# A change to a kernel

A Trainium2 kernel in raw Bass. Each change is traced through the code before it is run; then its result is given, and at the end why.

## The inputs

From the reference program:

~~~python
kernel_name = 'mk_gnn_ffn_d4_gnn_r8_af9ec4'
~~~

The reference program's inputs, by name, type and shape:

~~~text
x: float32 [384, 512]
src: int32 [6144]
dst: int32 [6144]
L0_gnn_Wv: float32 [512, 512]
L0_gnn_bv: float32 [512]
L0_gnn_Ww: float32 [1024, 1024]
L0_gnn_bw: float32 [1024]
L0_gnn_Wa: float32 [128, 1]
L0_gnn_ba: float32 [1]
L0_gnn_gamma: float32 [512]
L0_gnn_beta: float32 [512]
L1_gnn_W0: float32 [512, 512]
L1_gnn_b0: float32 [512]
L1_gnn_W1: float32 [512, 512]
L1_gnn_b1: float32 [512]
L1_gnn_W2: float32 [512, 512]
L1_gnn_b2: float32 [512]
L1_gnn_gn_weight: float32 [512]
L1_gnn_gn_bias: float32 [512]
L1_gnn_gn_mean_scale: float32 [512]
L1_ffn_w_up: float32 [256, 512]
L1_ffn_w_down: float32 [512, 256]
L2_gnn_W: float32 [512, 512]
L2_gnn_b: float32 [512]
L2_ffn_w_gating: float32 [512, 6]
L2_ffn_gamma: float32 [512]
L2_ffn_w1: float32 [6, 512, 256]
L2_ffn_w2: float32 [6, 256, 512]
L3_gnn_W_self: float32 [512, 512]
L3_gnn_W_neigh: float32 [512, 512]
L3_gnn_bias: float32 [512]
L3_gnn_gamma: float32 [512]
L3_gnn_beta: float32 [512]
L3_ffn_gate_w: float32 [64, 512]
L3_ffn_gate_b: float32 [64]
L3_ffn_w1: float32 [64, 512, 256]
L3_ffn_w3: float32 [64, 512, 256]
L3_ffn_w2: float32 [64, 256, 512]
~~~

## The kernel

This version passes the check below. Parts that the changes do not touch are left out, as marked.

~~~python
from contextlib import ExitStack
import concourse.bass as bass
from concourse import mybir
N = 384
D = 512
E = 6144
P = 128
NT = N // P
KD = D // P
ET = E // P
H = 8
HD = D // H
# ... lines 13 to 21 left out
NEG = -3.0e38
NEG_FLOOR = -1.0e37
ROUND = 1.5 * 2.0 ** 23
# ... lines 25 to 30 stand in the diff
TOK = 512
CAP = 64
NOV = 8
# ... lines 34 to 40 left out
f16 = mybir.dt.float16
# ... lines 42 to 50 left out
def build(nc, a, out):
    ctx = ExitStack()
    with ctx:
        def sb(name, cols, dt=f32):
            return ctx.enter_context(nc.sbuf_tensor(name, [P, cols], dt))
        sems = {}
        def S(name):
            if name not in sems:
                sems[name] = ctx.enter_context(nc.semaphore(name))
            return sems[name]
        tab_src = nc.dram_tensor("tab_src", (N, ROW), f32, kind="Internal").ap()
        tab_dst = nc.dram_tensor("tab_dst", (N, ROW), f32, kind="Internal").ap()
        score = nc.dram_tensor("score", (N * N, H), f32, kind="Internal").ap()
        tok_tab = nc.dram_tensor("tok_tab", (TOK, D), f32, kind="Internal").ap()
        slot_tab = nc.dram_tensor("slot_tab", (N * E3, 4), i32, kind="Internal").ap()
        pick_out = nc.dram_tensor("pick_out", (N * K3, D), f32, kind="Internal").ap()
        R1 = sb("R1", 18432)
        R2 = sb("R2", 18688)
        WK = R1[:, 15360:18432]
        x_s = sb("x_s", NT * D)
        late = [sb(f"late{j}", n) for j, n in enumerate((3328, 3200, 3072))]
        cnt_s, cntI_s, wq = late[0][:, 0:NT * N], late[0][:, NT * N:2 * NT * N], late[0][:, 2304:3328].bitcast(bf16)
        rows, dinv_bc, rdeg_bc, w_e = (late[1][:, a_:b_] for a_, b_ in ((0, 2048), (2048, 2432), (2432, 2816), (2816, 3200)))
        xn_s, xT_s = late[2][:, 0:NT * D], late[2][:, NT * D:NT * D + KD * N]
# ... lines 75 to 92 stand in the diff
        rec = sb("rec", NT * K3 * 4, i32)
        sm = sb("sm", 1536)
        smi = sb("smi", 32, u32)
        x3 = x_s[:, :].rearrange("p (t d) -> p t d", t=NT)
        xn3 = xn_s[:, :].rearrange("p (t d) -> p t d", t=NT)
        xT = xT_s[:, :].rearrange("p (k n) -> p k n", k=KD)
# ... lines 99 to 113 stand in the diff
        ga = [r1(10240 + ROW * j, ROW) for j in range(7)] + [R2[:, 12288 + ROW * j:12288 + ROW * j + ROW] for j in range(6)]
        gd = [r1(ROW * j, ROW) for j in range(NGD)]
        mt = [r1(3072 * j, 3072).rearrange("p (n h) -> p n h", h=H) for j in range(NT)]
# ... lines 117 to 130 left out
        V = [R2[:, o:o + H * HV].rearrange("p (h c) -> p h c", c=HV) for o in (B0, B0 + H * HV, B0 + 5120)]
# ... lines 132 to 148 left out
        xg = [R2[:, D * j:D * j + D] for j in range(NXG)]
        xeT = [R2[:, 2048 + D * j:2048 + D * j + D].rearrange("p (k n) -> p k n", k=KD) for j in range(2)]
# ... lines 151 to 159 left out
        b2r, b3r, g3r, be3r = (rows[:, D * j:D * j + D] for j in range(4))
# ... lines 161 to 169 left out
        wg_s = sb("wg_s", KD * E2)
        wg = wg_s[:, :].rearrange("p (k n) -> p k n", k=KD)
        iota_m = sb("iota_m", N, f16)
        tok_w = sb("tok_w", NT * E3 * 4, bf16)
        tok_w4 = tok_w[:, :].rearrange("p (t e c) -> p t e c", t=NT, e=E3)
        over_tw = sb("over_tw", NT * NOV * 4, bf16)
        over_tw4 = over_tw[:, :].rearrange("p (t e c) -> p t e c", t=NT, e=NOV)
        slot_tok = sb("slot_tok", NTILE, i32)
        slot_f = sb("slot_f", 2 * NTILE)
        place1_s = sb("place1", NT * E3)
        place1 = place1_s[:, :].rearrange("p (t e) -> p t e", t=NT)
        over_place = sb("over_place", NT * NOV)
        over_place3 = over_place[:, :].rearrange("p (t e) -> p t e", t=NT)
        over_id = sb("over_id", NOV, i32)
        load_s = sb("load_s", E3)
        tri8 = sb("tri8", G3 * G3)
# ... lines 186 to 194 left out
        pb = [ctx.enter_context(nc.psum_tensor(f"bank{j}", [P, 512], f32)) for j in range(8)]
# ... lines 196 to 205 left out
        def V_(name, n):
            if name not in small:
                small[name] = sm[:, used[0]:used[0] + n]
                used[0] += n
                assert used[0] <= 1536
            return small[name]
# ... lines 212 to 214 left out
        def rest(eng, one_expert, before=None, after=None):
# ... lines 216 to 227 left out
        def _(sp):
            sp.dma_start(x3, xin.rearrange(tiles, p=P)).then_inc(S("x_loaded"), 16)
            sp.dma_start(src_i, srcd.rearrange("(p t) -> p t", p=P)).then_inc(S("edges_loaded"), 16)
            sp.dma_start(dst_i, dstd.rearrange("(p t) -> p t", p=P)).then_inc(S("edges_loaded"), 16)
# ... lines 232 to 237 left out
            for t in range(NT):
                sp.wait_ge(S("src_rows_ready"), 2 * t + 2)
                sp.dma_start(tab_src[P * t:P * t + P, :], ab[t]).then_inc(S("src_rows_stored"), 16)
# ... lines 241 to 246 stand in the diff
            sp.dma_start(wu.rearrange("p (k n) -> p k n", k=KD), a["L1_wu"].rearrange(chunks, p=P)).then_inc(S("bit_w_loaded"), 16)
            sp.dma_start(wd.rearrange("p (k n) -> p k n", k=2), a["L1_wd"].rearrange(chunks, p=P)).then_inc(S("bit_w_loaded"), 16)
            sp.wait_ge(S("consts_ready"), 1)
            spare = tok_tab[0:2 * P, :].rearrange("(p c) (j d) -> p c j d", c=2, d=P)[:, 1]
            sp.dma_start(spare, ident[:, None, :].to_broadcast([P, D // P, P])).then_inc(S("tokens_stored"), 16)
            sp.wait_ge(S("no_token_ready"), 5)
            slots = slot_tab.rearrange("(s p e) c -> s p (e c)", s=NT, p=P)
# ... lines 254 to 261 stand in the diff
            for i in range(1, NT):
                sp.dma_start(mt[i], score[N * P * i:N * P * (i + 1), :].rearrange("(p n) h -> p n h", p=P)).then_inc(S(f"read_back{i}"), 16)
            for j, name in enumerate(("L2_b", "L3_bias", "L3_gamma", "L3_beta")):
                sp.dma_start(rows[:, D * j:D * j + D], a[name].partition_broadcast(P)).then_inc(S("rows_loaded"), 16)
# ... lines 266 to 300 left out
            for e in range(E3, E3 + NOV):
                over_e = sp.value_load(over_id[0:1, e - E3:e - E3 + 1], min_val=0, max_val=E3 - 1)
                sp.wait_ge(S("y_psum"), tile_of(e - NWB) + 1)
                sp.dma_start(wbuf[e % NWB], a["L3_w"][bass.ds(over_e, 1)].rearrange("e p n -> p (e n)")).then_inc(S(f"expert_w{e % NWB}"), 16)
            def load_rest(sp, s, e, nth_):
                sp.wait_ge(S("rest_turn"), nth_)
                sp.dma_start(rest_rec[:, :], slot_tab.rearrange("(s p e) c -> s p e c", s=NT, p=P)[s, :, bass.ds(e, 1), :]).then_inc(S("rest_loaded"), 16)
                sp.dma_start(wbuf[0], a["L3_w"][bass.ds(e, 1)].rearrange("e p n -> p (e n)")).then_inc(S("rest_loaded"), 16)
# ... lines 309 to 314 left out
        def _(pool):
            done = [0]
            def step(ins):
                done[0] += 1
                ins.then_inc(S("pool_step"), 1)
                pool.wait_ge(S("pool_step"), done[0])
            imprecise = dict(allow_small_or_imprecise_dtypes=True)
            step(pool.memset(ident[:, :], 0.0))
# ... lines 323 to 330 stand in the diff
            step(pool.tensor_copy(onesb[:, :], ones[:, :]))
            step(pool.iota(iota_h[:, :], pattern=[[1, N]], base=0, channel_multiplier=0, **imprecise))
            step(pool.iota(iota64[:, :], pattern=[[1, E3]], base=0, channel_multiplier=0, **imprecise))
            step(pool.iota(fall48[:, :], pattern=[[0, 3], [-1, 16]], base=16, channel_multiplier=0, **imprecise))
            step(pool.memset(tri8[:, :], 1.0))
            t8 = tri8[:, :].rearrange("p (g m) -> p g m", g=G3)
            step(pool.affine_select(out=t8, in_=t8, compare_op=ALU.is_gt, fill=0.0, base=0,
                                    pattern=[[1, G3], [-1, G3]], channel_multiplier=0))
# ... lines 339 to 341 left out
            step(pool.memset(rec[:, :], 0))
            step(pool.iota(iota_m[:, 0:P], pattern=[[2, P]], base=-TOK, channel_multiplier=0, **imprecise))
            step(pool.iota(iota_m[:, P:N], pattern=[[1, N - P]], base=-2 * P, channel_multiplier=0, **imprecise))
            for table, n in ((tok_w4, E3), (over_tw4, NOV)):
                step(pool.iota(table[:, 0, :, 0], pattern=[[0, n]], base=-TOK, channel_multiplier=2, **imprecise))
                step(pool.iota(table[:, 1:NT, :, 0], pattern=[[P, NT - 1], [0, n]], base=-2 * P, channel_multiplier=1, **imprecise))
            step(pool.memset(V_("zero", 1), 0.0))
            step(pool.memset(V_("minus_round", 1), -ROUND))
            step(pool.memset(V_("plus_round", 1), ROUND))
            step(pool.iota(rec4[:, 0, :, 0], pattern=[[0, K3]], base=0, channel_multiplier=2))
            step(pool.iota(rec4[:, 1:NT, :, 0], pattern=[[P, NT - 1], [0, K3]], base=2 * P, channel_multiplier=1))
            pool.iota(rec4[:, :, :, 1], pattern=[[P * K3, NT], [1, K3]], base=0, channel_multiplier=K3).then_inc(S("consts_ready"), 1)
            pool.memset(ga[NGF - 1], NEG).then_inc(S("no_token_ready"), 1)
            pool.wait_ge(S("no_token_ready"), 5)
            fill = score.rearrange("n h -> (n h)").rearrange("(q p c) -> q p c", p=P, c=1024)
            for q in range(9):
                pool.dma_start(fill[q], ga[NGF - 1][:, 0:1024]).then_inc(S("score_filled"), 16)
            pool.wait_ge(S("edge_idx_ready"), 1)
            pool.wait_ge(S("src_rows_stored"), 16 * NT)
            def gather_src(t):
                j = t % NGF
                if t == NGF - 1:
                    pool.wait_ge(S("score_filled"), 16 * 9)
# ... lines 365 to 371 stand in the diff
                    pool.wait_ge(S("rows_added"), t - NGD + 1)
                pool.indirect_dma_start(out=gd[j], out_offset=None, in_=tab_dst[:, :],
# ... lines 374 to 396 stand in the diff
                step(pool.memset(xg[j], 0.0))
            pool.wait_ge(S("tokens_stored"), 16 * (NT + 1))
            def gather_tokens(i):
# ... lines 400 to 406 left out
                pool.indirect_dma_start(out=xg[j], out_offset=None, in_=tok_tab[:, :],
                                        in_offset=bass.IndirectOffsetOnAxis(ap=slot_tok[:, i:i + 1], axis=0),
                                        bounds_check=TOK - 1, oob_is_err=False).then_inc(S(f"tokens_gathered{j}"), 16)
# ... lines 410 to 413 left out
            def scatter_records():
                pool.wait_ge(S("slots_filled"), 16 * NT)
                for t in range(NT):
                    pool.wait_ge(S("picks_ready"), t + 1)
                    for k in range(K3):
                        c = t * K3 + k
                        pool.indirect_dma_start(out=slot_tab[:, :], out_offset=bass.IndirectOffsetOnAxis(ap=pick_row[:, c:c + 1], axis=0),
                                                in_=rec4[:, t, k, :], in_offset=None, bounds_check=N * E3 - 1,
                                                oob_is_err=False).then_inc(S("slots_written"), 16)
# ... lines 423 to 425 left out
            def move_rest(pool, s, e, nth_):
                pool.wait_ge(S("rest_loaded"), nth_ * 32)
                hold(0)
                pool.indirect_dma_start(out=xg[0], out_offset=None, in_=tok_tab[:, :],
                                        in_offset=bass.IndirectOffsetOnAxis(ap=rest_rec[:, 0:1], axis=0),
                                        bounds_check=TOK - 1, oob_is_err=False).then_inc(S("rest_gathered"), 16)
# ... lines 432 to 435 left out
        def _(pe):
            def transposes(norm, t, src=xn3):
                pe.wait_ge(S("xn_ready"), nth(norm, t + 1))
                for k in range(KD):
                    last = pe.transpose(pb[t][:, P * k:P * k + P], src[:, t, P * k:P * k + P], ident[:, :])
# ... lines 441 to 446 left out
            def keep_busy(bank, products):
                for _ in range(products):
                    pe.matmul(pb[bank][:, :], onesb[:, :], identb[:, None, :].to_broadcast([P, D // P, P]), start=True, stop=True)
# ... lines 450 to 452 left out
            for t in range(NT):
# ... lines 454 to 456 left out
                for half in range(2):
                    if t:
                        pe.wait_ge(S("src_half_ready"), 2 * (t - 1) + half + 1)
                    project(t, 3 + half, xT, Ww[:, 0:4, D * half:D * half + D]).then_inc(S("src_rows_psum"), 1)
            pe.wait_ge(S("Ww_loaded_dst"), 32)
            for t in range(NT):
                for half in range(2):
# ... lines 464 to 482 stand in the diff
                        pe.wait_ge(S("Wv_loaded"), 64)
                    project(v, 3 + v, xT, Wv).then_inc(S("V_psum"), 1)
                pe.wait_ge(S("onehot_ready"), e + 1)
                for s in range(NT):
                    last = pe.matmul(pb[s][:, 0:N], oh[:, e % 2, 0, P * s:P * s + P], oh[:, e % 2, 1, :],
# ... lines 488 to 494 stand in the diff
            for s in range(NT):
                pe.matmul(pb[7][:, 0:N], ones[:, :], cnt[:, s, :], start=(s == 0), stop=(s == NT - 1))
            pe.wait_ge(S("bit_abs_ready"), 2)
            pe.matmul(pb[6][:, 8:10], ones[:, :], V_("wabs", 2), start=True, stop=True).then_inc(S("deg_neigh_psum"), 1)
            pe.wait_ge(S("V_ready"), NT)
            def transpose_scores(i, c):
                pe.wait_ge(S("shifted_ready"), NT * i + c + 1)
                for half in range(2):
# ... lines 503 to 505 left out
                    for j in range(4):
                        last = pe.transpose(pb[u % 2][:, P * j:P * j + P], mt[i][:, P * c:P * c + P, 4 * half + j], ident[:, :])
                    last.then_inc(S("scoresT_psum"), 1)
            def attend(i, c):
# ... lines 510 to 512 left out
                for h in range(H):
# ... lines 514 to 547 left out
            for t in range(NT):
                for k in range(KD):
                    pe.matmul(pb[3 + t][:, P * k:P * k + P], ident[:, :], x3[:, t, P * k:P * k + P], start=(k == 0), stop=False, skip_group_check=True)
            for k in range(KD):
                pe.wait_ge(S("hT_ready"), 2 * KD + k + 1)
                for t in range(NT):
                    last = pe.matmul(pb[3 + t][:, P * k:P * k + P], xT[:, k, P * t:P * t + P], ident[:, :], start=False, stop=True, skip_group_check=True)
# ... lines 555 to 557 left out
            for t in range(NT):
                pe.wait_ge(S("bitq_ready"), t + 1)
                for k in range(KD):
                    last = pe.transpose(pb[t][:, P * k:P * k + P], xn3[:, t, P * k:P * k + P], ident[:, :])
# ... lines 562 to 571 left out
            for t in range(NT):
                pe.wait_ge(S("bitq_ready"), NT + t + 1)
                for c in range(2):
                    last = pe.transpose(pb[t][:, P * c:P * c + P], hb[:, t, P * c:P * c + P], ident[:, :])
# ... lines 576 to 610 left out
            for t in range(NT):
                last = pe.transpose(pb[6][:, 400 + 8 * t:400 + 8 * t + E2], gT[0:E2, 0, P * t:P * t + P], ident[0:E2, 0:E2])
# ... lines 613 to 695 left out
            def find_part(i, lo, hi, o):
                for e, part in parts(i):
                    for t in range(NT):
                        last = pe.matmul(pb[6][part, o:o + hi - lo], slot_oh[i % NOH][:, t, part], tok_w4[:, t, e, lo:hi], start=(t == 0), stop=(t == NT - 1), tile_position=(0, part.start))
# ... lines 700 to 706 left out
            def transpose_tokens(i):
# ... lines 708 to 710 left out
                for k in range(KD):
                    last = pe.transpose(pb[3][:, P * k:P * k + P], xg[i % NXG][:, P * k:P * k + P], ident[:, :])
# ... lines 713 to 723 left out
            def transpose_hidden(i):
# ... lines 725 to 728 left out
                for c in range(2):
                    last = pe.transpose(pb[6][:, P * c:P * c + P], hmid[i % 2][:, P * c:P * c + P], ident[:, :])
# ... lines 731 to 789 left out
            def multiply_rest(pe, s, e, nth_):
                pe.wait_ge(S("rest_gathered"), nth_ * 16)
                for k in range(KD):
                    last = pe.transpose(pb[3][:, P * k:P * k + P], xg[0][:, P * k:P * k + P], ident[:, :])
# ... lines 794 to 799 left out
                for c in range(2):
                    last = pe.transpose(pb[6][:, P * c:P * c + P], hmid[0][:, P * c:P * c + P], ident[:, :])
# ... lines 802 to 813 left out
        def _(act_):
# ... lines 815 to 836 left out
            for t in range(NT):
                for half in range(2):
                    act_.wait_ge(S("src_rows_psum"), 2 * t + half + 1)
# ... lines 840 to 846 stand in the diff
                act_.wait_ge(S("scoresT_psum"), u + 1)
                act_.activation(pT[u], pb[u % 2][:, :], ACT.Exp).then_inc(S("probs_ready"), 1)
# ... lines 849 to 861 left out
            for l in range(3):
                act_.wait_ge(S("hw_psum"), NT * l + 2)
                act_.activation(xws[:, 1, :], pb[4][:, :], ACT.Copy, scale=V_("dinv", 3)[:, 1:2]).then_inc(S("hw1_ready"), 1)
                for k in range(KD):
                    act_.wait_ge(S("scaled_ready"), KD * l + k + 1)
                    act_.activation(gT[:, k, :], gT[:, k, :], ACT.Relu, bias=bcol[l][:, k:k + 1],
                                    accum_out=V_("gsum", 4)[:, k:k + 1]).then_inc(S("relu_ready"), 1)
                    act_.wait_ge(S("shift_ready"), KD * l + k + 1)
                    act_.activation(sq_scr[:, :], gT[:, k, :], ACT.Square, bias=V_("nshift", 4)[:, k:k + 1],
                                    accum_out=V_("gsq", 4)[:, k:k + 1]).then_inc(S("square_ready"), 1)
# ... lines 872 to 913 left out
            for t in range(NT):
                act_.activation(V_("ex6", 24)[:, 8 * t:8 * t + E2], V_("raw6", 24)[:, 8 * t:8 * t + E2], ACT.Exp,
                                bias=V_("nm6", 3)[:, t:t + 1], accum_out=V_("es6", 3)[:, t:t + 1]).then_inc(S("ex6_ready"), 1)
# ... lines 917 to 977 left out
        def _(dve):
            issued = [0]
            def go(ins):
                issued[0] += 1
                return ins.then_inc(S("dve_step"), 1)
            def settle():
                dve.wait_ge(S("dve_step"), issued[0])
            def one(ins):
                go(ins)
                settle()
            def bc(ap, shape):
                return ap.to_broadcast(shape)
            ts, tt, stt = dve.tensor_scalar, dve.tensor_tensor, dve.scalar_tensor_tensor
# ... lines 991 to 994 left out
            def roots(ins):
                asked[0] += 1
                ins.then_inc(S("root_asked"), 1)
                settle()
                dve.wait_ge(S("root_ready"), asked[0])
            def settle_but(n):
                dve.wait_ge(S("dve_step"), issued[0] - n)
# ... lines 1002 to 1006 left out
            def add_norm(scr):
                def add(t):
                    settle_but(0)
                    stt(x3[:, t, :], scr[:, t, :], rstd[:, t:t + 1], x3[:, t, :], ALU.mult, ALU.add).then_inc(S("x_ready"), 1)
                return add
            def layernorm(src, dst, norm=None, produce=None, produced=None, part=slice(0, D)):
                for step in range(NT + 2):
                    if step < NT and produce is not None:
                        produce(step)
                    if 1 <= step <= NT:
                        if produced is not None:
                            produced(step - 1)
                        go(dve.bn_stats(st[:, step - 1, :], src[:, step - 1, :]))
                    if step >= 2:
                        settle_but(1 if step <= NT else 0)
                        aggregate(step - 2)
                first_root = asked[0] - NT
                for step in range(NT + 1):
                    t = step - 1
                    if step < NT:
                        dve.wait_ge(S("root_ready"), first_root + step + 1)
                        go(dve.reciprocal(rstd[:, step:step + 1], rstd[:, step:step + 1]))
                    if t >= 0:
                        settle_but(1 if step < NT else 0)
# ... lines 1031 to 1035 left out
                if norm is None:
                    settle()
# ... lines 1038 to 1046 left out
                ts(dst[:, t, :], src[:, t, :], mv[:, t, 0:1], rstd[:, t:t + 1], ALU.subtract, ALU.mult).then_inc(S("xn_ready"), 1)
            dve.wait_ge(S("x_loaded"), 16)
            layernorm(x3, xn3, "1")
# ... lines 1050 to 1065 stand in the diff
            go(ts(waR, war, 1.0 - SLOPE, None, ALU.mult))
            settle()
            heads = "p (h c) -> p h c"
            waL3 = bc(waL[:, None, :], [P, H // 2, P])
            def linear_part(row, half, ready, bias=None):
                own, o = lsc[:, D * half:D * half + D].rearrange(heads, h=H // 2), 2 * D + H // 2 * half
                share = row[:, o:o + H // 2]
                one(tt(own, row[:, D * half:D * half + D].rearrange(heads, h=H // 2), waL3, ALU.mult))
# ... lines 1074 to 1083 left out
            for t in range(NT):
                dve.wait_ge(S("src_rows_stored"), 16 * NT)
                dve.wait_ge(S("Ww_loaded_dst"), 32)
                for half in range(2):
                    dve.wait_ge(S("dst_rows_psum"), 2 * t + half + 1)
# ... lines 1089 to 1098 stand in the diff
                    dve.wait_ge(S("onehot_used"), t - 1)
# ... lines 1100 to 1122 stand in the diff
                    dve.wait_ge(S("V_psum"), v + 1)
                    go(dve.tensor_copy(V[v][:, :, HD], ones[:, 0:H]))
                    tt(V[v][:, :, 0:HD], pb[3 + v][:, :].rearrange(heads, h=H), bvr.rearrange(heads, h=H), ALU.add).then_inc(S("V_ready"), 1)
                if t == 32:
                    dve.wait_ge(S("bit_w_loaded"), 32)
                    dve.tensor_reduce(wabs[:, 0:1], wu, AX, ALU.add, apply_absolute_value=True).then_inc(S("bit_abs_ready"), 1)
# ... lines 1129 to 1144 stand in the diff
                go(dve.tensor_copy(cnt[:, s, :], pb[s][:, 0:N]))
            settle()
            go(dve.tensor_copy(cntI_s[:, :], cnt_s[:, :]))
            outdeg = V_("outdeg", 3)
            go(dve.tensor_reduce(outdeg, cnt, AX, ALU.add))
            settle()
            for s in range(NT):
                go(tt(cntI[:, s, P * s:P * s + P], cntI[:, s, P * s:P * s + P], ident[:, :], ALU.add))
            settle()
            dve.engine_nop().then_inc(S("cnt_ready"), 1)
# ... lines 1155 to 1159 left out
            def row_max(i):
                m = nmax[:, H * i:H * i + H]
# ... lines 1162 to 1171 left out
                one(dve.tensor_reduce(m, half_max[:, 0:192].rearrange("p (n h) -> p h n", h=H), AX, ALU.max))
                one(ts(m, m, NEG_FLOOR, -1.0, ALU.max, ALU.mult))
                for c in range(NT):
                    part = mt[i][:, P * c:P * c + P, :]
                    tt(part, part, bc(m[:, None, :], [P, P, H]), ALU.add).then_inc(S("shifted_ready"), 1)
# ... lines 1177 to 1183 left out
            go(ts(wsc, pb[6][:, 8:10], 1.0 / (D * F1), EPS, ALU.mult, ALU.max))
            settle()
# ... lines 1186 to 1190 left out
            def take_attended(t):
                dve.wait_ge(S("attended_psum"), t + 1)
                own = [pb[2 + 2 * t + j][:, 0:4 * HV].rearrange("p (h c) -> p h c", c=HV) for j in range(2)]
                for j in range(2):
                    go(ts(rs[:, H * t + 4 * j:H * t + 4 * j + 4], own[j][:, :, HD], 1e-30, None, ALU.max))
                settle()
                one(dve.reciprocal(rs[:, H * t:H * t + H], rs[:, H * t:H * t + H]))
                for j in range(2):
                    go(tt(y0[:, t, 256 * j:256 * j + 256].rearrange("p (h c) -> p h c", c=HD), own[j][:, :, 0:HD],
                          bc(rs[:, H * t + 4 * j:H * t + 4 * j + 4, None], [P, 4, HD]), ALU.mult))
                settle()
                ts(ye[:, t, :], y0[:, t, :], 0.0, None, ALU.min).then_inc(S("ymin_ready"), 1)
                go(stt(yr[:, t, :], y0[:, t, :], 0.0, xn3[:, t, :], ALU.max, ALU.add))
            def add_elu(t):
# ... lines 1205 to 1209 left out
                go(stt(yr[:, t, :], y0[:, t, :], mv[:, t, 0:1], g0r, ALU.subtract, ALU.mult))
# ... lines 1211 to 1225 left out
            go(stt(first, xn3[:, :, 64:112], 0.5, bc(fall48[:, None, :], [P, NT, 48]), ALU.is_gt, ALU.mult))
            go(ts(mark, xn3[:, :, 0], 0.5, None, ALU.is_gt))
            go(ts(flags[:, :, 1:3], xn3[:, :, 39:41], 0.5, None, ALU.is_gt))
            go(ts(V_("rstd_1", 3), rstd, 1.0, None, ALU.add))
            settle()
            far = V_("far", 9)
            go(dve.tensor_reduce(far, V_("first", 144).rearrange("p (c i) -> p c i", i=16), AX, ALU.max))
            stt(V_("nmr", 3), mv[:, :, 0], -1.0, rstd, ALU.mult, ALU.mult).then_inc(S("shifter_in_ready"), 1)
            go(tt(both, shl, shr, ALU.mult))
            settle()
# ... lines 1236 to 1239 left out
            settle()
# ... lines 1241 to 1245 left out
            settle()
            go(ts(val, ii[:, :, 1], 4, None, ALU.logical_shift_left))
            go(tt(amp, shl, shr, ALU.add))
            settle()
            go(tt(val, val, ii[:, :, 0], ALU.bitwise_or))
            go(ts(amp, amp, 2.0, None, ALU.mult))
            settle()
            go(tt(left, val, ii[:, :, 2], ALU.logical_shift_left))
            go(tt(right, val, ii[:, :, 2], ALU.logical_shift_right))
            settle()
# ... lines 1256 to 1258 left out
            settle()
            go(dve.tensor_copy(leftf, left))
            go(tt(rightf, rightf, shr, ALU.mult))
            settle()
# ... lines 1263 to 1266 left out
            settle()
# ... lines 1268 to 1270 left out
            settle()
            ones2 = first[:, :, 0:32].rearrange("p t (c i) -> p t c i", i=16)
            one(tt(ones2, bc(iota64[:, None, None, 0:16], [P, NT, 2, 16]), bc(nibs[:, :, :, None], [P, NT, 2, 16]), ALU.is_equal))
            go(tt(first[:, :, 0:32], first[:, :, 0:32], bc(amp[:, :, None], [P, NT, 32]), ALU.mult))
            settle()
# ... lines 1276 to 1284 left out
            def shift(l, k):
                dve.wait_ge(S("relu_ready"), KD * l + k + 1)
                stt(nshift[:, k:k + 1], gsum[:, k:k + 1], -1.0 / N, bcol[5][:, k:k + 1], ALU.mult, ALU.mult).then_inc(S("shift_ready"), 1)
            def graph_norm(l, k):
# ... lines 1289 to 1292 left out
                one(stt(add, nshift[:, k:k + 1], m, bcol[4][:, k:k + 1], ALU.mult, ALU.add))
                ts(xT[:, k, :], gT[:, k, :], m, add, ALU.mult, ALU.add).then_inc(S("hT_ready"), 1)
            one(dve.reciprocal(dinv_bc[:, :], dinv_bc[:, :]))
            def quantise_weights(j, w):
                q, low = wq[:, 1024 * j:1024 * j + 1024], WK[:, 1536:2048].bitcast(bf16)
                go(ts(q, w, half_sc[:, j:j + 1], None, ALU.is_gt))
                one(ts(low, w, half_sc[:, 2 + j:3 + j], None, ALU.is_lt))
                one(tt(q, q, low, ALU.subtract))
                dve.engine_nop().then_inc(S("wq_ready"), 1)
# ... lines 1302 to 1335 left out
            settle()
# ... lines 1337 to 1350 left out
            settle()
# ... lines 1352 to 1361 left out
            def add_bit_linear(t):
                dve.wait_ge(S("bit_psum"), NT + t + 1)
                stt(x3[:, t, :], pb[3 + t][:, :], isc[:, t:t + 1], x3[:, t, :], ALU.mult, ALU.add).then_inc(S("x_ready"), 1)
            layernorm(x3, xn3, "5", add_bit_linear, x_tile_ready(3))
            for t in range(NT):
                dve.wait_ge(S("graph5_psum"), t + 1)
                dve.wait_ge(S("bias5_ready"), t + 1)
                stt(xws[:, t, :], pb[3 + t][:, :], dis[:, t:t + 1], xws[:, t, :], ALU.mult, ALU.add).then_inc(S("hw5_ready"), 1)
# ... lines 1370 to 1388 left out
            dve.engine_nop().then_inc(S("gate6_raw6_ready"), 1)
# ... lines 1390 to 1392 left out
            for t in range(NT):
# ... lines 1394 to 1402 left out
                settle()
                one(ts(gm6[:, 8 * t:8 * t + 8], iota64[:, 0:8], idx[:, t:t + 1], den6[:, t:t + 1], ALU.is_equal, ALU.mult))
            def add_expert6(e, t):
# ... lines 1406 to 1409 left out
                stt(x3[:, t, :], pb[(3, 4, 5, 7)[j % 4]][:, :], gm6[:, 8 * t + e:8 * t + e + 1], x3[:, t, :],
# ... lines 1411 to 1420 left out
            dve.engine_nop().then_inc(S("x_ready"), NT)
# ... lines 1422 to 1426 left out
            for t in range(NT):
# ... lines 1428 to 1431 left out
                go(stt(ye7[:, t, :], y6[:, t, :], mv[:, t, 0:1], g3r, ALU.subtract, ALU.mult))
                dve.wait_ge(S("root_ready"), asked[0])
                one(dve.reciprocal(rstd[:, t:t + 1], rstd[:, t:t + 1]))
                stt(x3[:, t, :], ye7[:, t, :], rstd[:, t:t + 1], x3[:, t, :], ALU.mult, ALU.add).then_inc(S("x_ready"), 1)
# ... lines 1436 to 1440 left out
            one(tt(biased, scores8, bc(gateb[:, None, :], [P, NT, E3]), ALU.add))
# ... lines 1442 to 1444 left out
            settle()
# ... lines 1446 to 1448 left out
            other, own = bc(g3[:, :, None, :], [P, NT, G3, G3]), bc(g3[:, :, :, None], [P, NT, G3, G3])
# ... lines 1450 to 1472 left out
            def onehots(i):
                if i >= NOH:
                    dve.wait_ge(S("slots_psum"), i - NOH + 1)
                for e, part in parts(i):
                    for t in range(NT):
                        if e < E3:
                            ts(slot_oh[i % NOH][:, t, part], iota_h[:, 1:CAP + 1], place1[:, t, e:e + 1], None, ALU.is_equal).then_inc(S("slot_onehot"), 1)
                        else:
                            ts(slot_oh[i % NOH][:, t, part], iota_h[:, CAP + 1:CAP + OVER + 1], over_place3[:, t, e - E3:e - E3 + 1], None, ALU.is_equal).then_inc(S("slot_onehot"), 1)
            def take_slots(i):
                dve.wait_ge(S("slots_psum"), i + 1)
                v = pb[6][:, F3:F3 + 4]
                ts(slot_tok[:, i:i + 1], v[:, 0:1], float(TOK), None, ALU.add).then_inc(S("slot_ready"), 1)
# ... lines 1486 to 1497 left out
            def spread_slots(i):
# ... lines 1499 to 1501 left out
                ts(spread[i % NSM], iota_m[:, :], slot_f[:, 2 * i:2 * i + 1], None, ALU.is_equal).then_inc(S("spread_ready"), 1)
            def split_result(i):
# ... lines 1504 to 1506 left out
                stt(y_left, pb[7][:, :], slot_f[:, 2 * i + 1:2 * i + 2], y_part[i % 2][0], ALU.mult, ALU.subtract).then_inc(S("y_left_ready"), 1)
# ... lines 1508 to 1545 left out
            def take_code(i):
                dve.wait_ge(S("slots_psum"), i)
                ts(slot_tok[:, i:i + 1], pb[6][:, F3:F3 + 1], float(TOK), None, ALU.add).then_inc(S("early_codes"), 1)
                dve.tensor_copy(slot_f[:, 2 * i:2 * i + 1], pb[6][:, F3:F3 + 1]).then_inc(S("early_codes"), 1)
            onehots(1)
            for e, part in parts(0):
                for t in range(NT):
                    ts(first_oh[:, t, part], iota_h[:, 1:CAP + 1], place1[:, t, e:e + 1], None, ALU.is_equal).then_inc(S("first_onehot"), 1)
# ... lines 1554 to 1623 left out
            def gate_rest(dve, s, e, nth_):
# ... lines 1625 to 1627 left out
                ts(rest_code, rest_tok, -float(TOK), None, ALU.add).then_inc(S("rest_named"), 1)
                dve.wait_ge(S("rest_named"), 2 * nth_)
                ts(rest_oh, iota_m[:, :], rest_code, rest_rec[:, 2:3].bitcast(f32), ALU.is_equal, ALU.mult).then_inc(S("rest_spread"), 1)
# ... lines 1631 to 1636 left out
def kernel(x, src, dst, **w):
# ... lines 1638 to 1663 left out
    ins = {k: nc.dram_tensor(k, v.shape, mybir.dt.from_np(v.dtype), kind="ExternalInput").ap() for k, v in arrays.items()}
# ... lines 1665 to 1668 left out
~~~

## The check

Each version is built for the chip and then run in the instruction-level simulator with its race detector on. The run must end, and the outputs must be finite and agree with the reference within bounds. A version can fail by a data race, a semaphore race, a deadlock, NaN or inf, wrong values, a read of memory that it has not written, or a refusal by the build. The simulator fills memory that was never written with NaN and refuses most reads of bytes that still belong to an earlier tile. The race detector takes semaphore waits and drains, with what follows from them, as order. Queue order serves between TensorE's matmuls and transposes, except in the row-tile case below; on another engine it does not order a compute instruction's write after an earlier compute instruction's read, whatever the distance. It also counts as data races, when nothing orders them, two engines on one PSUM bank and 32-partition quadrant, reads included; two matmuls from different row tiles of one tiling mode into one bank and quadrant; and two Pool instructions in which different Q7 cores both read or both write the same 16 partitions, the cores being counted from each operand's start partition. A wait on an engine's compute instruction covers its earlier compute instructions. Most reads of SBUF or PSUM bytes last written under another tensor's name are refused, padding included.

## Change 1, to the kernel above

~~~diff
--- before.py
+++ after.py
@@ -25,6 +25,8 @@
 SLOPE = 0.01
 ROW = 2 * D + H
 NGF = 13
+HA = 7
+NEARLY = 9
 NGD = 6
 V_FROM = 4
 NWB = 11
@@ -75,18 +77,15 @@
         cols = sb("cols", 28)
         gateb = sb("gateb", E3)
         ident = sb("ident", P)
-        ident16 = sb("ident16", 2 * P, f16)
         identb = sb("identb", P, bf16)
         onesb = sb("onesb", P, bf16)
-        before_s = sb("before_s", 2 * P)
-        ones, tri = before_s[:, 0:P], before_s[:, P:2 * P]
+        ones = sb("ones", P)
         trib = sb("trib", P, bf16)
         iota_h = sb("iota_h", N, f16)
         iota64 = sb("iota64", E3)
         fall48 = sb("fall48", 48)
         e_i = sb("e_i", 3 * ET, i32)
-        e_f = sb("e_f", 4 * ET)
-        e_h = sb("e_h", 2 * ET, f16)
+        e_f = sb("e_f", 2 * ET)
         slot0 = sb("slot0", E3 * 4, i32)
         rest_rec = sb("rest_rec", 4, i32)
         most = sb("most", 1, i32)
@@ -99,15 +98,13 @@
         cnt = cnt_s[:, :].rearrange("p (t n) -> p t n", t=NT)
         cntI = cntI_s[:, :].rearrange("p (t n) -> p t n", t=NT)
         src_i, dst_i, row_i = (e_i[:, j * ET:(j + 1) * ET] for j in range(3))
-        src_f, dst_f, key_f, dup_f = (e_f[:, j * ET:(j + 1) * ET] for j in range(4))
-        src_h, dst_h = e_h[:, 0:ET], e_h[:, ET:2 * ET]
+        src_f, dst_f = (e_f[:, j * ET:(j + 1) * ET] for j in range(2))
         w_e3 = w_e[:, :].rearrange("p (t h) -> p t h", h=H)
         rec4 = rec[:, :].rearrange("p (t k c) -> p t k c", t=NT, k=K3)
         def r1(o, n, **kw):
             return R1[:, o:o + n]
         Ww = r1(0, 8192).rearrange("p (c n) -> p c n", c=8)
         Wv = r1(8192, 2048).rearrange("p (k n) -> p k n", k=KD)
-        dup_s = R2[:, 1024:1536].bitcast(bf16)
         prod = [R2[:, 1536:2560], r1(ROW * NGD, 1024)]
         lsc = prod[0]
         ab = [R2[:, 2560 + ROW * j:2560 + ROW * j + ROW] for j in range(NT)]
@@ -241,6 +238,7 @@
             for t in range(NT):
                 sp.wait_ge(S("dst_rows_ready"), 2 * t + 2)
                 sp.dma_start(tab_dst[P * t:P * t + P, :], ab[t]).then_inc(S("dst_rows_stored"), 16)
+            sp.wait_ge(S("rows_added"), 3)
             sp.dma_start(Wv, a["L0_Wv"].rearrange(chunks, p=P)).then_inc(S("Wv_loaded"), 16)
             for row, name in ((bvr, "L0_bv"), (g0r, "L0_gamma"), (b0r, "L0_beta")):
                 sp.dma_start(row, a[name].partition_broadcast(P)).then_inc(S("Wv_loaded"), 16)
@@ -254,8 +252,7 @@
             for q in range(NT):
                 sp.dma_start(slots[q], slot0[:, :]).then_inc(S("slots_filled"), 16)
             sp.wait_ge(S("V_ready"), NT)
-            for j in range(2):
-                sp.wait_ge(S(f"scores_stored{j}"), 8 * ET)
+            sp.wait_ge(S("scores_stored"), 16 * ET)
             own = score[0:N * P, :].rearrange("(p n) h -> p n h", p=P)
             sp.dma_start(mt[0][:, 0:N // 2], own[:, 0:N // 2]).then_inc(S("half_back"), 16)
             sp.dma_start(mt[0][:, N // 2:N], own[:, N // 2:N]).then_inc(S("read_back0"), 16)
@@ -323,8 +320,6 @@
             step(pool.affine_select(out=ident[:, :], in_=ident[:, :], compare_op=ALU.not_equal, fill=1.0, base=0,
                                     pattern=[[-1, P]], channel_multiplier=1))
             step(pool.memset(ones[:, :], 1.0))
-            step(pool.affine_select(out=tri[:, :], in_=ones[:, :], compare_op=ALU.is_gt, fill=0.0, base=0,
-                                    pattern=[[-1, P]], channel_multiplier=1))
             step(pool.affine_select(out=trib[:, :], in_=ones[:, :], compare_op=ALU.is_gt, fill=0.0, base=0,
                                     pattern=[[1, P]], channel_multiplier=-1))
             step(pool.tensor_copy(identb[:, :], ident[:, :]))
@@ -365,7 +360,7 @@
                 if t >= NGF:
                     pool.wait_ge(S("rows_added"), t - NGD + 1)
                 pool.indirect_dma_start(out=ga[j], out_offset=None, in_=tab_src[:, :],
-                                        in_offset=bass.IndirectOffsetOnAxis(ap=src_i[:, t:t + 1], axis=0)).then_inc(S("first_src_rows") if t < NGF else S(f"edge_rows{t % NGD}"), 16)
+                                        in_offset=bass.IndirectOffsetOnAxis(ap=src_i[:, t:t + 1], axis=0)).then_inc(S("first_src_rows") if t < NEARLY else S("next_src_rows") if t < NGF else S(f"edge_rows{t % NGD}"), 16)
             def gather_dst(t):
                 j = t % NGD
                 if t >= NGD:
@@ -374,23 +369,26 @@
                                         in_offset=bass.IndirectOffsetOnAxis(ap=dst_i[:, t:t + 1], axis=0)).then_inc(S(f"edge_rows{j}"), 16)
             def scatter_score(t):
                 pool.wait_ge(S("w_ready"), t + 1)
-                if t >= 2:
-                    pool.wait_ge(S(f"scores_stored{t % 2}"), 16 * (t // 2))
+                if t:
+                    pool.wait_ge(S("scores_stored"), 16 * t)
                 pool.indirect_dma_start(out=score[:, :], out_offset=bass.IndirectOffsetOnAxis(ap=row_i[:, t:t + 1], axis=0),
                                         in_=w_e3[:, t, :], in_offset=None, bounds_check=N * N - 1,
-                                        oob_is_err=False).then_inc(S(f"scores_stored{t % 2}"), 16)
-            for t in range(NGF):
+                                        oob_is_err=False).then_inc(S("scores_stored"), 16)
+            for t in range(NEARLY):
                 gather_src(t)
             pool.wait_ge(S("dst_rows_stored"), 16 * NT)
             for t in range(4):
                 gather_dst(t)
+            for t in range(NEARLY, NGF):
+                gather_src(t)
             for t in range(ET):
-                if t >= 1:
-                    scatter_score(t - 1)
+                if t >= 2:
+                    scatter_score(t - 2)
                 if t + 4 < ET:
                     gather_dst(t + 4)
                 if NGF <= t + 4 < ET:
                     gather_src(t + 4)
+            scatter_score(ET - 2)
             scatter_score(ET - 1)
             pool.wait_ge(S("x_ready"), NT * 6)
             for j in range(1, NXG):
@@ -464,19 +462,9 @@
                     if t:
                         pe.wait_ge(S("dst_half_ready"), 2 * (t - 1) + half + 1)
                     project(t, (5, 0)[half], xT, Ww[:, 4:8, D * half:D * half + D]).then_inc(S("dst_rows_psum"), 1)
-            pe.wait_ge(S("edge_idx_ready"), 1)
             pe.wait_ge(S("src_half_ready"), 2 * NT)
             pe.wait_ge(S("dst_half_ready"), 2 * NT)
             for e in range(ET):
-                if e % 4 == 0:
-                    g = e // 4
-                    if g >= 2:
-                        pe.wait_ge(S("dup_used"), g)
-                    for j in range(4):
-                        o = pb[6 + g % 2][:, P * j:P * j + P]
-                        pe.matmul(o, src_h[:, e + j:e + j + 1].to_broadcast([P, P]), ident16[:, 0:P], start=True, stop=False)
-                        last = pe.matmul(o, dst_h[:, e + j:e + j + 1].to_broadcast([P, P]), ident16[:, P:2 * P], start=False, stop=True)
-                    last.then_inc(S("key_psum"), 1)
                 if e % 4 == 2 and V_FROM <= e // 4 < V_FROM + NT:
                     v = e // 4 - V_FROM
                     if v == 0:
@@ -488,7 +476,6 @@
                                      start=(e == 0), stop=(e == ET - 1))
                 last.then_inc(S("onehot_used"), 1)
             pe.wait_ge(S("cnt_ready"), 1)
-            pe.wait_ge(S("dup_used"), 12)
             for t in range(NT):
                 for s in range(NT):
                     pe.matmul(pb[6][:, t:t + 1], cnt[:, s, P * t:P * t + P], ones[:, 0:1], start=(s == 0), stop=(s == NT - 1))
@@ -840,7 +827,7 @@
                     act_.activation(ab[t][:, D * half:D * half + D], pb[3 + half][:, :], ACT.Copy).then_inc(S("src_half_ready"), 1)
             for t in range(ET):
                 act_.wait_ge(S("prod_ready"), t + 1)
-                for h in range(H):
+                for h in range(HA):
                     own = prod[t % 2][:, P * h:P * h + P]
                     act_.activation(own, own, ACT.Copy, accum_out=w_e3[:, t, h:h + 1]).then_inc(S("heads_summed"), 1)
             for u in range(2 * NT * NT):
@@ -1050,16 +1037,9 @@
             dve.wait_ge(S("edges_loaded"), 32)
             go(dve.tensor_copy(src_f, src_i))
             go(dve.tensor_copy(dst_f, dst_i))
-            go(dve.tensor_copy(src_h, src_i))
-            go(dve.tensor_copy(dst_h, dst_i))
-            settle()
-            one(stt(key_f, src_f, float(N), dst_f, ALU.mult, ALU.add))
+            settle()
+            stt(row_i, src_f, float(N), dst_f, ALU.mult, ALU.add).then_inc(S("edge_idx_ready"), 1)
             dve.wait_ge(S("consts_ready"), 1)
-            go(ts(ident16[:, 0:P], ident[:, :], float(N), None, ALU.mult))
-            dve.tensor_copy(ident16[:, P:2 * P], ident[:, :]).then_inc(S("dve_step"), 1)
-            issued[0] += 1
-            settle()
-            dve.engine_nop().then_inc(S("edge_idx_ready"), 1)
             dve.wait_ge(S("rows0_loaded"), 32)
             waL, waR = V_("waL", P), V_("waR", P)
             go(ts(waL, war, SLOPE, None, ALU.mult))
@@ -1089,10 +1069,9 @@
                     tt(ab[t][:, D * half:D * half + D], pb[(5, 0)[half]][:, :], bwr[:, D * half:D * half + D], ALU.add).then_inc(S("dst_half_ready"), 1)
                     dve.wait_ge(S("dst_half_ready"), 2 * t + half + 1)
                     linear_part(ab[t], half, S("dst_rows_ready"), bar)
-            dup_scr = dup_s
-            wabs, dup0_f = V_("wabs", 2), V_("dup0_f", ET // 4)
+            wabs = V_("wabs", 2)
             def add_linear(t):
-                dve.wait_ge(S("heads_summed"), H * (t + 1))
+                dve.wait_ge(S("heads_summed"), HA * (t + 1))
                 tt(w_e3[:, t, :], w_e3[:, t, :], ga[t % NGF][:, 2 * D:ROW], ALU.add).then_inc(S("w_ready"), 1)
             for t in range(ET):
                 if t >= 2:
@@ -1100,23 +1079,6 @@
                 go(ts(oh[:, t % 2, 0, :], iota_h[:, :], src_f[:, t:t + 1], None, ALU.is_equal))
                 ts(oh[:, t % 2, 1, :], iota_h[:, :], dst_f[:, t:t + 1], None, ALU.is_equal).then_inc(S("onehot_ready"), 1)
                 settle()
-                if t % 4 == 0:
-                    g = t // 4
-                    dve.wait_ge(S("key_psum"), g + 1)
-                    keys = pb[6 + g % 2]
-                    for j in range(4):
-                        e = t + j
-                        lo = P * (j - 1) if j else 0
-                        go(stt(dup_scr[:, 256 * j:256 * j + P * (j + 1) - lo], keys[:, lo:P * (j + 1)], key_f[:, e:e + 1],
-                               before_s[:, 0:2 * P] if j else tri, ALU.is_equal, ALU.mult, accum_out=dup_f[:, e:e + 1]))
-                    if g:
-                        go(stt(dup_scr[:, P:2 * P], pb[7 - g % 2][:, 3 * P:4 * P], key_f[:, t:t + 1], ones,
-                               ALU.is_equal, ALU.mult, accum_out=dup0_f[:, g:g + 1]))
-                        settle()
-                        go(tt(dup_f[:, t:t + 1], dup_f[:, t:t + 1], dup0_f[:, g:g + 1], ALU.add))
-                    settle()
-                    stt(row_i[:, t:t + 4], dup_f[:, t:t + 4], 262144.0, key_f[:, t:t + 4], ALU.mult, ALU.add).then_inc(S("dup_used"), 1)
-                    dve.wait_ge(S("dup_used"), g + 1)
                 if t % 4 == 3 and V_FROM <= t // 4 < V_FROM + NT:
                     v = t // 4 - V_FROM
                     dve.wait_ge(S("Wv_loaded"), 64)
@@ -1129,16 +1091,23 @@
                     dve.tensor_reduce(wabs[:, 1:2], wd, AX, ALU.add, apply_absolute_value=True).then_inc(S("bit_abs_ready"), 1)
                 j = t % NGF
                 if t == 0:
-                    dve.wait_ge(S("first_src_rows"), 16 * NGF)
+                    dve.wait_ge(S("first_src_rows"), 16 * NEARLY)
+                if t == NEARLY:
+                    dve.wait_ge(S("next_src_rows"), 16 * (NGF - NEARLY))
                 dve.wait_ge(S(f"edge_rows{t % NGD}"), 16 * sum(1 if e < NGF else 2 for e in range(t % NGD, t + 1, NGD)))
                 tt(ga[j], ga[j], gd[t % NGD], ALU.add).then_inc(S("rows_added"), 1)
                 dve.wait_ge(S("rows_added"), t + 1)
                 if t >= 2:
-                    dve.wait_ge(S("heads_summed"), H * (t - 1))
-                stt(prod[t % 2].rearrange(heads, h=H), ga[j][:, 0:2 * D].rearrange(heads, h=H), 0.0, bc(waR[:, None, :], [P, H, P]),
-                    ALU.max, ALU.mult).then_inc(S("prod_ready"), 1)
+                    dve.wait_ge(S("heads_summed"), HA * (t - 1))
+                stt(prod[t % 2][:, 0:P * HA].rearrange(heads, h=HA), ga[j][:, 0:P * HA].rearrange(heads, h=HA), 0.0,
+                    bc(waR[:, None, :], [P, HA, P]), ALU.max, ALU.mult).then_inc(S("prod_ready"), 1)
+                settle()
+                for h in range(HA, H):
+                    go(stt(prod[t % 2][:, P * h:P * h + P], ga[j][:, P * h:P * h + P], 0.0, waR, ALU.max, ALU.mult,
+                           accum_out=w_e3[:, t, h:h + 1]))
                 if t:
                     add_linear(t - 1)
+            settle()
             add_linear(ET - 1)
             dve.wait_ge(S("onehot_used"), ET)
             for s in range(NT):
~~~

### Trace

1. The hunks, in order.
- Constants `HA = 7`, `NEARLY = 9` are added.
- `ident16`, `before_s`, `tri`, `e_h` are dropped; `ones` becomes its own tensor; `e_f` shrinks to 2·ET.
- The views `key_f`, `dup_f`, `src_h`, `dst_h`, `dup_s` are dropped.
- SP: `wait_ge(rows_added, 3)` before the `Wv` load into R1[8192:10240].
- SP: one wait `scores_stored >= 16*ET` replaces two.
- Pool: the `tri` select is dropped.
- Pool: `gather_src` for t in 9..12 increments `next_src_rows`.
- Pool: scatters are chained on one semaphore and lag by 2; gathers 9..12 move behind `gather_dst(0..3)`.
- PE: the key matmuls into pb[6], pb[7] go, with waits on `edge_idx_ready` and `dup_used`.
- PE: the wait `dup_used >= 12` goes.
- ACT: 7 heads per tile instead of 8.
- DVE: `row_i` is computed directly, with `edge_idx_ready` on that instruction.
- DVE: `add_linear` waits on `HA*(t+1)`.
- DVE: the duplicate-marking block goes.
- DVE: new gather waits; `prod` is split, head 7 is summed on DVE into `w_e3[:, t, 7]`; two `settle()` calls are added.

2. Semaphore counts. ET = 6144/128 = 48.
- `first_src_rows`: t = 0..8, 9·16 = 144, wait `16 * NEARLY` = 144, the full count.
- `next_src_rows`: t = 9..12, 64, wait 16·4 = 64 at t = 9, before `ga[9]` is first read.
- `scores_stored`: the loop issues scatters 0..45, then 46 and 47; the total 768 equals SP's wait. Scatter t waits for 16·t, so one scatter at a time is in flight and each value has one meaning.
- `heads_summed`: 7 per tile, 336 in all; `add_linear(47)` waits 336; t = 2 waits 7.
All counts agree.

3. Does `edge_rows{j}` become ambiguous? `gather_dst(t)` and `gather_src(t)` for t ≥ 13 wait `rows_added >= t-5`, that is the add of tile t-6, which followed DVE's wait on the same semaphore. For t = 13, j = 1: the wait is 16·(1+1+2) = 64, with both DMAs needed. The moved gathers do not touch these semaphores.

4. Deadlock? Pool at trip t waits `w_ready >= t-1` (`add_linear(t-2)`, in DVE trip t-1) and `rows_added >= t-1`. DVE trip t-1 needs gathers for tile t-1, issued in Pool trip t-5. `gather_src(12)` waits `score_filled` 144, issued earlier on Pool. SP's `rows_added >= 3` needs DVE trips 0..2 up to the add of trip 2, which need gathers 0..8, `gather_dst(0..2)`, `onehot_used` 1 and `heads_summed` 7; none needs `Wv_loaded`, first waited at DVE t = 19 and PE e = 18. The later SP loads (`bit_w_loaded`, waited at t = 32) are only delayed. No cycle exists in the printed lines.

5. The new DVE sequence in trip t. `settle()` counts only `go` instructions; at that point the last counted one is the first one-hot `ts`, already settled (or the V copy, already covered by the `rows_added` wait), so it does not cover the `prod_ready` instruction. That instruction writes `prod[t%2][:, 0:896]`; the head-7 instruction writes columns 896..1023. The ranges are disjoint, and ACT touches only 0..895. Both only read `ga[j]`, written by the add, covered by `rows_added >= t+1`.

6. Write after write on `prod[t%2][:, 896:1024]`: trip t-2's head-7 `go` is covered by the `settle()` after the one-hots in trip t-1. In trip 0, `prod[0]` is also `lsc`. The last `linear_part` writes and reads it; its tail is left out. It ends in `dst_rows_ready`, then SP's store, Pool's `dst_rows_stored` wait, `gather_dst(0)` and DVE's `edge_rows0` wait, which orders it.

7. `w_e3[:, t, :]`. ACT writes columns 0..6 and DVE column 7, different bytes. `add_linear(t-1)` in trip t reads column 7 of tile t-1, written by a `go` in trip t-1 and settled in trip t. For t = 47 the added `settle()` precedes `add_linear(47)`. The same instruction form with `accum_out` was used by the removed block. Whether the accumulation is a sum for `max`, `mult` is not printed; the removed block counted matches with `op1 = mult`, which indicates a sum.

8. Reuse of `ga[j]`. `gather_src(t)` overwrites the slot of tile t-13 after `rows_added >= t-5`, the add of trip t-6. A wait on it covers earlier DVE instructions, including the head-7 read in trip t-13 and `add_linear(t-13)` in trip t-12. The slot is free by then.

9. `row_i`. It is written once from settled `src_f`, `dst_f`; the largest value 383·384+383 = 147455 is exact in fp32, and an i32 output from `stt` existed before. Pool waits `edge_idx_ready >= 1` before any gather or scatter. That increment used to follow DVE's `consts_ready` wait; Pool is itself the producer, and DVE still waits on it next.

10. Waits lost on PE. `edge_idx_ready` guarded `src_h`, `ident16` only. `dup_used` guarded pb[6], pb[7] against DVE's key reads, which are gone. pb[6] and pb[7] are next written after `cnt_ready`, a late DVE event; earlier users of those banks, if any, sit in left-out lines. The count matmuls into pb[0..2] still wait `dst_half_ready`, `onehot_ready`. DVE's lost `key_psum` wait covered PE's projections; the `dst_rows_psum` waits cover the last of them.

11. Does delaying `Wv` collide? R1[8192:10240] lies above `gd` (6·1032 = 6192), `prod[1]` (6192..7215) and below `ga[0]` at 10240. `bvr`, `g0r`, `b0r` have left-out locations; a later load only adds order before it, and readers wait `Wv_loaded` 64.

12. Duplicate edges. The removed block pushed `row_i` out of bounds (+262144) for an edge when a matching key stood in the same tile under `tri` (column below partition index) or in the previous tile. The reach of exactly one previous tile matches the old two scatters in flight. Now scatters are serial, so duplicates across tiles are ordered. Duplicates inside one tile are no longer filtered: one scatter can name a `score` row twice. With 8128 pairs per tile, 48 tiles and 147456 keys, uniform edges give about 2.6 such pairs; the input generator is not printed.

13. Does that change values? The Trainium skill, "DMA: Bandwidth & Descriptors", states that with a repeated destination index in one scatter one writer's data lands, and warns that indices must be unique. Two edges with the same (src, dst) gather the same rows of `tab_src` and `tab_dst` and run the same arithmetic, so both writers carry identical 8 values. The result is the same whichever lands. The multiplicity enters through `cnt`, which is untouched. Whether the simulator refuses or flags a repeated index within one DMA, the Trainium skill does not say, and the check's list of races names no such case.

14. Space shrinks, and no removed name is read in the printed lines; `ones[:, :]`, `ones[:, 0:H]`, `ones[:, 0:1]` slice a tensor legally.

15. Weighing. No certain fault was found. The riskiest ordered access is `add_linear` reading `w_e3[:, t, 7]`, closed by the `settle()` calls of step 7. The open risk is the repeated row within one scatter, harmless in value by step 13 but possibly reported as a write conflict. The forecast is a pass.

Verdict before the run: it passes the check (chance of passing: 70 in 100).

### Result

The version passed the check.

## Why change 1 passed

A near version failed with a data race:

~~~text
RaceCondition: Single-core race (core 0)
WRITE(score) without proper synchronization with prior op WRITE(score) that updates scores_stored to 32, but this WRITE only waited on scores_stored >= 0. Both are SDMA packets (numbered per (queue, engine) ring, over the whole run, in the order their producers registered them): prior is packet #30 on SWDGE queue 0 (qPoolDynamic) engine 8; current is packet #32 on SWDGE queue 0 (qPoolDynamic) engine 8: same ring (engine 8), but no packet from #30 up to (not including) #32 carries DMB or WB, and a bit on the later packet itself orders nothing before it. Remedy: DMB or WB on the earlier packet ( [cut]
[cut]
~~~

From that version to this one (the hunks that bear on the fault; 4 others are left out):

~~~diff
--- before.py
+++ after.py
@@ -369,4 +370,6 @@
             def scatter_score(t):
                 pool.wait_ge(S("w_ready"), t + 1)
+                if t:
+                    pool.wait_ge(S("scores_stored"), 16 * t)
                 pool.indirect_dma_start(out=score[:, :], out_offset=bass.IndirectOffsetOnAxis(ap=row_i[:, t:t + 1], axis=0),
                                         in_=w_e3[:, t, :], in_offset=None, bounds_check=N * N - 1,
~~~

The weakest place is `score`. The change removes the block that pushed duplicate edges out of bounds (`262144.0`), so two neighbouring scatters can name the same row. In the earlier kernel that block covered a tile and the tile before it, and the wait on `scores_stored{t % 2}` ordered scatters two or more apart. Now `pool.wait_ge(S("scores_stored"), 16 * t)` does all of it: scatter t is issued only after t scatters have each posted the full 16.

The near version lacks that wait. Its message names two writes of `score`. The prior one takes `scores_stored` to 32, likely scatter 1. The other waited only for >= 0 and is likely a later scatter that repeats a row. Here scatter 2 waits for 32.

The rule is in the message and in the Trainium skill, "DMA: Bandwidth & Descriptors", which agree: sharing a queue or DMA engine does not order two DMAs' writes; the completion semaphore does.

A row repeated inside one scatter stays unfiltered. That page warns that only one writer's data lands. By the code both writers carry the same 8 values, since they share (src, dst). The chip was not run.

The trace in hindsight. Steps 2 and 12 decided it: 48 scatters chained at 16·t, total 768. Step 15 ranked the `add_linear` read as riskiest; the near run points to the scatter wait.

Step 10 is false in "guarded `src_h`, `ident16` only": the removed PE matmuls also read `dst_h`, which is dropped too.

Step 6 rested on the left-out tail of `linear_part`, step 10 on left-out bank users, step 7 on a guess that `accum_out` sums. The pass settles these for the simulator. It also shows no report over a repeated row inside one scatter, though nothing printed shows that the inputs contain one; the 2.6 assumes uniform edges.

To carry over. When a change removes the code that filters duplicate indices before indirect scatters into one DRAM tensor, check that each scatter waits for the previous one's full completion count, and that rows repeated inside one scatter carry identical data.
